# A change to a kernel

A Trainium2 kernel in raw Bass. Each change is traced through the code before it is run; then its result is given, and at the end why.

## The inputs

The reference program's inputs, by name, type and shape:

~~~text
x: float32 [8, 56, 128]
ctx_1024: float32 [8, 1500, 128]
L0_xattn_sa_ln_g: float32 [128]
L0_xattn_sa_ln_b: float32 [128]
L0_xattn_sa_in_w: float32 [384, 128]
L0_xattn_sa_in_b: float32 [384]
L0_xattn_sa_out_w: float32 [128, 128]
L0_xattn_sa_out_b: float32 [128]
L0_xattn_ca_q_ln_g: float32 [128]
L0_xattn_ca_q_ln_b: float32 [128]
L0_xattn_ca_kv_ln_g: float32 [128]
L0_xattn_ca_kv_ln_b: float32 [128]
L0_xattn_ca_in_w: float32 [384, 128]
L0_xattn_ca_in_b: float32 [384]
L0_xattn_ca_out_w: float32 [128, 128]
L0_xattn_ca_out_b: float32 [128]
L0_xattn_moe_ln_g: float32 [128]
L0_xattn_moe_ln_b: float32 [128]
L0_xattn_router_w: float32 [8, 128]
L0_xattn_router_b: float32 [8]
L0_xattn_e_fc1_w: float32 [8, 512, 128]
L0_xattn_e_fc1_b: float32 [8, 512]
L0_xattn_e_fc2_w: float32 [8, 128, 512]
L0_xattn_e_fc2_b: float32 [8, 128]
L1_xattn_Wq: float32 [128, 128]
L1_xattn_bq: float32 [128]
L1_xattn_Wk: float32 [128, 128]
L1_xattn_bk: float32 [128]
L1_xattn_Wv: float32 [128, 128]
L1_xattn_bv: float32 [128]
L1_xattn_Wo: float32 [128, 128]
L1_xattn_bo: float32 [128]
L1_xattn_ln_gamma: float32 [128]
L1_xattn_ln_beta: float32 [128]
~~~

## The kernel

This version passes the check below. Parts that the changes do not touch are left out, as marked.

~~~python
from contextlib import ExitStack
import numpy as np
import concourse.bass as bass
from concourse import mybir
ALU = mybir.AluOpType
ACT = mybir.ActivationFunctionType
AX = mybir.AxisListType
F32 = mybir.dt.float32
BF16 = mybir.dt.bfloat16
B, L, D, T = 8, 56, 128, 1500
H, DH = 16, 8
E, DFF = 8, 512
# ... lines 13 to 24 left out
KC = 125
NCH = T // KC
STEPS = NCH
HSTEP = STEPS // 2
TPAD = KC * (NCH - 1) + 128
THIRD = T // 3
CPT = NCH // 3
VW = 9
VCOLS = 160
# ... lines 34 to 52 left out
def spread_tiles(own, per):
    tiles = [(0, j) for j in range(TILES - own, TILES)] + [(1, j) for j in range(TILES)]
    assert sum(map(sum, per)) == len(tiles)
    dealt = iter(tiles)
    return [[[next(dealt) for _ in range(count)] for count in step] for step in per]
STEP_TILES = [spread_tiles(0, per) for per in STEP_TILES]
FIRST_TILES = spread_tiles(TILES - START_TILES, FIRST_TILES)
OWN_MX_STEP, NEXT_MX_STEP = 2, 8
FIRST_OWN_MX_STEP, FIRST_NEXT_MX_STEP = 4, 8
VALUE_STEPS, LAST_VALUE_STEPS = (0, 4, 8), tuple(range(0, STEPS, 2))
# ... lines 63 to 76 stand in the diff
        self.par = c % 2
        self.u = c if it is None else it * 2 + c
    def __add__(self, d):
        return Unit(self.s, self.it, self.c + d)
    def exists(self):
        return 0 <= self.c < B
    def later(self, d):
        g = B * self.s + self.c + d
        return Unit(g // B, None, g % B) if g < 2 * B else None
    def first(self):
# ... lines 87 to 103 left out
    def count(self, per, off):
        base = (B * self.s + self.c) * per + off
        return base if self.it is None else self.it * (2 * per) + base
# ... lines 107 to 112 left out
def wait(eng, sem, value):
    if not isinstance(value, int) or value > 0:
        eng.wait_ge(sem, value)
# ... lines 116 to 120 left out
OUT_MISC = (1, 3, 4)
def token_tiles(n):
    return range(TT) if n < 2 else range(HT * (n % 2), HT * (n % 2 + 1))
def build_kernel(nc, x_in, ctx_in, ctxT_in, watt_in, vec_in, rows_in, rwT_in, w1T_in, w2T_in, b2_in,
                 ident_in, mask_in, out):
    with ExitStack() as ctx:
        def sb(name, shape, dt=F32):
            return ctx.enter_context(nc.sbuf_tensor(name, shape, dt))
        def sem(name):
            return ctx.enter_context(nc.semaphore(name))
        ST = ctx.enter_context(nc.psum_tensor("ST", [128, 2, 2, 512], F32))
        SM = ctx.enter_context(nc.psum_tensor("SM", [128, 2, 512], F32))
        PO = ctx.enter_context(nc.psum_tensor("PO", [128, 512], F32))
        MI = ctx.enter_context(nc.psum_tensor("MI", [128, 512], F32))
        MX = [ST[0:MROWS * 4, k % 2, 0, 4 * PC:4 * PC + L].bitcast(BF16) for k in (NEXT_MX_STEP, OWN_MX_STEP)]
        MX_APART = MI[0:MROWS * 4, 0:L].bitcast(BF16)
# ... lines 137 to 142 stand in the diff
        rwT = sb("rwT", [128, E])
        b2 = sb("b2", [E, 128])
        xt = sb("xt", [TP, TT, D])
        xn = sb("xn", [TP, TT, D])
        hT = sb("hT", [128, N])
        xstat = sb("xstat", [TP, TT, 6])
        xmv = sb("xmv", [TP, TT, 2])
        xvar = sb("xvar", [TP, TT])
        xrstd = sb("xrstd", [TP, TT])
        half_neg = sb("half_neg", [128, 16])
# ... lines 153 to 160 left out
        kf = sb("kf", [128, T])
        kr = sb("kr", [128, T])
        ksplit = [sb(f"ksplit{i}", [128, 3, T], BF16) for i in range(2)]
        kst = [sb(f"kst{i}", [KROWS, PAIRS, TPAD], BF16) for i in range(2)]
        cxs = sb("cxs", [128, 2 * NCH * D])
        cx = [cxs[0:KC, NCH * D * i:NCH * D * (i + 1)].rearrange("p (c d) -> p c d", d=D) for i in range(2)]
        cstat = sb("cstat", [KC, NCH, 6])
        cmv = [sb(f"cmv{i}", [KC, NCH, 2]) for i in range(2)]
        cvar = [sb(f"cvar{i}", [KC, NCH]) for i in range(2)]
        crstd = [sb(f"crstd{i}", [KC, NCH]) for i in range(2)]
        xT = [sb(f"xT{i}", [128, T]) for i in range(2)]
        vaug = [sb(f"vaug{i}", [KC, NCH, VCOLS]) for i in range(2)]
# ... lines 173 to 189 left out
        wabs = sb("wabs", [128, 4])
        mean_w = sb("mean_w", [128, 128])
        gam = sb("gam", [128, 4])
# ... lines 193 to 208 left out
        K_BANKS = (ST[:, 0, 0], ST[:, 0, 1], MI)
        def tile_bank(j, banks):
            if j % banks < banks - 2:
                return ST[0:PC, 1, j % banks, 0:THIRD]
            return SM[0:PC, j % 2, 0:THIRD]
# ... lines 214 to 218 left out
            return vec[:, WB * layer + 2:WB * layer + 3]
        def ln_vec(n, which):
            at = 3 * WB + 2 * n + which
            return vec[:, at:at + 1]
        LN_SA, LN_CAQ, LN_CAKV, LN_MOE, LN_L1 = range(N_LN)
        X_LN = (LN_SA, LN_CAQ, LN_MOE, LN_MOE, LN_L1, LN_L1)
        B1_AT = 3 * WB + 2 * N_LN
        ld_mask, ld_rows, ld_member = sem("ld_mask"), sem("ld_rows"), sem("ld_member")
        ld_x, ld_vec, ld_w, ld_ones = sem("ld_x"), sem("ld_vec"), sem("ld_w"), sem("ld_ones")
        ld_ctx = [sem(f"ld_ctx{i}") for i in range(2)]
# ... lines 229 to 235 stand in the diff
            sem("lnt_full"), sem("hT_ready"), sem("qp_full"), sem("qf_ready"), sem("q1_ready"),
            sem("qr_ready"), sem("q2_ready"), sem("q3_ready"))
        qall_loaded = sem("qall_loaded")
        op_full, x_added = sem("op_full"), sem("x_added")
        sa_qp_full, sa_q, sa_kp_full, sa_k, sa_qbd, sa_vp_full, sa_v_evac, sa_sm_full, sa_max, sa_sub = (
            sem("sa_qp_full"), sem("sa_q"), sem("sa_kp_full"), sem("sa_k"), sem("sa_qbd"), sem("sa_vp_full"),
            sem("sa_v_evac"), sem("sa_sm_full"), sem("sa_max"), sem("sa_sub"))
        sa_exp, sa_tp_full, sa_pt, sa_pv, sa_po, sa_pot, sa_rden, sa_norm, sa_ont, sa_att = (
            sem("sa_exp"), sem("sa_tp_full"), sem("sa_pt"), sem("sa_pv"), sem("sa_po"), sem("sa_pot"),
            sem("sa_rden"), sem("sa_norm"), sem("sa_ont"), sem("sa_att"))
        wabs_ready, gam_full, gam_ready, thr_ready, tern1, tern2, tern3, wq_ready = (
            sem("wabs_ready"), sem("gam_full"), sem("gam_ready"), sem("thr_ready"), sem("tern1"), sem("tern2"),
            sem("tern3"), sem("wq_ready"))
        cstat_ready, cmv_ready, cvar_ready, crstd_ready, cn_ready = (
            sem("cstat_ready"), sem("cmv_ready"), sem("cvar_ready"), sem("crstd_ready"), sem("cn_ready"))
        xt_full, xt_evac, kp_full, k_evac, kr_done, k2_done, k3_done, vp_full, v_evac = (
            sem("xt_full"), sem("xt_evac"), sem("kp_full"), sem("k_evac"), sem("kr_done"), sem("k2_done"),
            sem("k3_done"), sem("vp_full"), sem("v_evac"))
        kst_loaded = [[sem(f"kst_loaded{h}{p}") for p in range(2)] for h in range(2)]
        qst_ready, sm_full, sm_red, nmx_ready, m1_ready, mparts_ready, mx_full, mx_evac = (
            sem("qst_ready"), sem("sm_full"), sem("sm_red"), sem("nmx_ready"), sem("m1_ready"),
            sem("mparts_ready"), sem("mx_full"), sem("mx_evac"))
        q_placed = [[sem(f"q_placed{h}{p}") for p in range(2)] for h in range(2)]
        shift_loaded = [[sem(f"shift_loaded{h}{p}") for p in range(2)] for h in range(2)]
        st_full, exp_done, pv_done, po_evac, pot_full, rden_ready, norm_done, ont_full, ont_evac = (
            sem("st_full"), sem("exp_done"), sem("pv_done"), sem("po_evac"), sem("pot_full"),
            sem("rden_ready"), sem("norm_done"), sem("ont_full"), sem("ont_evac"))
        rt_full, lg_ready, cmp_ready, rank_ready, gexp_in, gexp_done, gate_step, gates_ready = (
            sem("rt_full"), sem("lg_ready"), sem("cmp_ready"), sem("rank_ready"),
            sem("gexp_in"), sem("gexp_done"), sem("gate_step"), sem("gates_ready"))
        gt_full, gT_ready, b2_full, b2_added = sem("gt_full"), sem("gT_ready"), sem("b2_full"), sem("b2_added")
        fc1_full, gelu_done, fc2_step, expert_added = (
            sem("fc1_full"), sem("gelu_done"), sem("fc2_step"), sem("expert_added"))
        stored = sem("stored")
        block = ctx.enter_context(nc.Block())
        @block.sync
        def _(sp):
# ... lines 273 to 275 left out
            sp.dma_start(watt[:], watt_in.rearrange("l w i o -> i l w o")).then_inc(ld_w, 16)
            def load_ctx(n):
                if n.it is not None or n.c >= 2:
                    sp.wait_ge(xt_full, (n + -2).count(3, 3))
                src = ctx_in[bass.ds(n.u, 1)].rearrange("a (p c) d -> (a p) c d", c=NCH)
# ... lines 281 to 307 left out
            sp.wait_ge(padded, 1)
# ... lines 309 to 312 left out
            def restack(n, half):
# ... lines 314 to 317 left out
                for t in range(TERMS):
                    sp.dma_start(kst[n.par][t:SROWS:TERMS, 4 * half:4 * half + 4, 0:T],
                                 ksplit[n.par][64 * half:64 * half + 64, K_PART[t], :]
# ... lines 321 to 355 left out
            u0, u1 = Unit(0, None, 0), Unit(0, None, 1)
            load_ctx(Unit(0, None, 2))
            load_ctx(Unit(0, None, 3))
            restack(u0, 0)
            restack(u0, 1)
            load_qall(0)
            place(u1, 0)
            restack(u1, 0)
# ... lines 364 to 380 left out
        def _(pool):
            nc.gpsimd.memset(half_neg[:], -0.5)
            nc.gpsimd.memset(euler[:], float(np.e))
            nc.gpsimd.memset(mean_w[:], 1.0 / (D * D))
# ... lines 385 to 389 left out
            last.then_inc(padded, 1)
            def spread_q(b):
                pool.wait_ge(sa_q, 1)
                wait(pool, sa_sm_full, b - 1)
# ... lines 394 to 401 left out
            def ctx_rstd(n):
                pool.wait_ge(cvar_ready, n.count(1, 1))
                nc.gpsimd.tensor_tensor(crstd[n.par][:], cvar[n.par][:], half_neg[0:KC, 0:NCH], ALU.pow).then_inc(crstd_ready, 1)
            def ctx_normalise(n, thirds=range(3)):
                pool.wait_ge(crstd_ready, n.count(1, 1))
                for i in thirds:
                    for c in range(CPT * i, CPT * (i + 1)):
                        last = nc.gpsimd.tensor_scalar(cx[n.par][:, c], cx[n.par][:, c], cmv[n.par][:, c, 0:1],
                                                       crstd[n.par][:, c:c + 1], ALU.subtract, ALU.mult)
                    last.then_inc(cn_ready, 1)
            def k_rest(n, i):
                wait(pool, k3_done, n.count(3, i - 2))
                pool.wait_ge(k_evac, n.count(6, 2 * i + 2))
# ... lines 415 to 420 stand in the diff
                                        ALU.subtract).then_inc(k3_done, 1)
            def gates_exp(h):
                pool.wait_ge(gexp_in, h + 1)
                t = slice(HT * h, HT * (h + 1))
                nc.gpsimd.tensor_tensor(gates[:, t], euler[:, t], lg[:, t], ALU.pow).then_inc(gexp_done, 1)
            def k_parts(n, ln_unit, between=None):
                k_rest(n, 0)
                k_rest(n, 1)
                if between is not None:
# ... lines 430 to 434 left out
                if ln_unit is not None:
                    ctx_rstd(ln_unit)
            def window(n):
# ... lines 438 to 444 left out
                if n.s == 0 and (n + 4).exists():
                    ctx_rstd(n + 4)
                if n.s == 0 and n.c == 5:
                    token_rstd(2)
                if n.s == 1 and n.c == 0:
                    token_rstd(5)
            pool.wait_ge(padded, 1)
            token_rstd(0)
            u0, u1 = Unit(0, None, 0), Unit(0, None, 1)
            pool.wait_ge(ld_mask, 16)
# ... lines 455 to 464 stand in the diff
                    ctx_rstd(u0 + 2)
                if i in (4, 5, 6):
                    ctx_normalise(u1, (i - 4,))
                if i in (9, 10):
                    ctx_normalise(u0 + 2, (i - 9,))
                for kind, unit, third in SA_PIECES.get(i - 1, ()):
                    if kind == "k":
                        k_rest(u0, third)
                for kind, unit, third in SA_PIECES.get(i - 3, ()):
                    if kind == "k":
                        k_third_part(u0, third)
            token_rstd(1)
            ctx_normalise(u0 + 2, (2,))
            k_parts(u1, None)
            ctx_rstd(u0 + 3)
# ... lines 480 to 485 left out
        def _(act):
            def evac_sa_v():
                for i in range(2):
                    act.wait_ge(sa_vp_full, i + 1)
                    if i == 0:
                        act.wait_ge(v_ones, 1)
# ... lines 492 to 494 left out
            def evac_xT(n, thirds=range(3)):
                for i in thirds:
                    act.wait_ge(xt_full, n.count(3, i + 1))
                    if i == 0 and (n.it is not None or n.c >= 2):
                        act.wait_ge(vp_full, (n + -2).count(3, 3))
                    nc.scalar.activation(xT[n.par][:, THIRD * i:THIRD * (i + 1)], MI[:, 0:THIRD], ACT.Identity,
                                         bias=ln_vec(LN_CAKV, 1), scale=ln_vec(LN_CAKV, 0)).then_inc(xt_evac, 1)
            def evac_k(n, i, bank=MI):
                act.wait_ge(kp_full, n.count(3, i + 1))
                if i == 0:
# ... lines 505 to 510 stand in the diff
                                     bias=bias_k(n.s + 1)).then_inc(k_evac, 1)
            def evac_v(n, i):
                act.wait_ge(vp_full, n.count(3, i + 1))
                if i == 0:
                    if n.s == 0 and n.c < 2:
                        act.wait_ge(v_ones, 2)
                    else:
                        act.wait_ge(pv_done, (n + -2).count(STEPS, STEPS))
                dst = vaug[n.par][:, CPT * i:CPT * (i + 1), 0:H * VW].rearrange(
                    "k b (h c) -> k b h c", c=VW)[:, :, :, 0:DH]
                nc.scalar.activation(dst, MI[0:KC, :].rearrange("k (b h c) -> k b h c", b=CPT, c=DH),
                                     ACT.Copy).then_inc(v_evac, 1)
            def evac_mx(n, half):
# ... lines 524 to 527 left out
                bank = MX_APART if n.s == 1 and n.c == 0 and half == 0 else MX[half]
                nc.scalar.activation(mrow[:, half, :], bank, ACT.Copy
# ... lines 530 to 534 left out
            def exp_step(n, k):
                act.wait_ge(st_full, n.count(STEPS, k + 1))
                wait(act, pv_done, n.count(STEPS, k + 1 - PTB))
                nc.scalar.activation(PT[:, k % PTB], ST[:, k % 2, :, 0:4 * PC], ACT.Exp, scale=SCALE
                                     ).then_inc(exp_done, 1)
            def evac_po(n):
                act.wait_ge(pv_done, n.count(STEPS, STEPS))
                nc.scalar.activation(po[:], PO[:, 0:2 * PC], ACT.Copy).then_inc(po_evac, 1)
            def evac_on(n, bank=OT):
                act.wait_ge(ld_vec, 16)
                act.wait_ge(ont_full, n.count(1, 1))
                nc.scalar.activation(attnT[:, bass.ds(n.u * L, L)], bank, ACT.Identity,
# ... lines 547 to 578 left out
            nc.scalar.activation(identb[:], ident[:], ACT.Copy).then_inc(identb_ready, 1)
            act.wait_ge(ld_vec, 16)
            act.wait_ge(sa_kp_full, 1)
            nc.scalar.activation(k_sa[:], PO[:, 0:N], ACT.Identity, bias=bias_k(0)).then_inc(sa_k, 1)
            evac_sa_v()
            u0, u1 = Unit(0, None, 0), Unit(0, None, 1)
# ... lines 585 to 590 left out
            for i in range(SA_STEPS):
                pieces = SA_PIECES.get(i, ())
# ... lines 593 to 599 left out
                if 0 <= i - 1 < B:
                    b = i - 1
                    act.wait_ge(sa_tp_full, b + 1)
                    wait(act, sa_pv, b - 1)
# ... lines 604 to 607 left out
                if 0 <= i - 2 < B:
                    b = i - 2
                    act.wait_ge(sa_pv, b + 1)
                    wait(act, sa_pot, b)
                    nc.scalar.activation(po[:], PO[:, 0:2 * PC], ACT.Copy).then_inc(sa_po, 1)
                if len(pieces) > 1:
                    evac_piece(*pieces[1])
            for i in range(3):
                evac_k(u1, i, K_BANKS[i])
# ... lines 617 to 619 left out
            def gelu(h, i):
                g = CHUNKS * h + i
                act.wait_ge(fc1_full, g + 1)
                wait(act, fc2_step, g + 1 - CPE)
                nc.scalar.activation(h1[:, i % CPE], ST[:, 0, i % 2, 0:HN], ACT.Gelu,
                                     bias=vec[:, B1_AT + i:B1_AT + i + 1]).then_inc(gelu_done, 1)
            for h in range(2):
# ... lines 627 to 630 left out
                for i in range(CHUNKS):
                    if i + FC1_AHEAD < CHUNKS:
                        gelu(h, i + FC1_AHEAD)
                    if h == 0 and i == TAIL_FORTH:
                        evac_on(last, MI[:, 0:L])
# ... lines 636 to 642 left out
        def _(dve):
            def token_stats(n):
# ... lines 645 to 659 left out
                nc.vector.tensor_scalar(xvar[:, ts[0]:ts[-1] + 1], xmv[:, ts[0]:ts[-1] + 1, 1], EPS, None, ALU.add
                                        ).then_inc(xvar_ready, 1)
            def token_normalise(n):
                dve.wait_ge(xrstd_ready, n + 1)
                for t in token_tiles(n):
                    last = nc.vector.tensor_scalar(xn[:, t], xt[:, t], xmv[:, t, 0:1], xrstd[:, t:t + 1],
                                                   ALU.subtract, ALU.mult)
                last.then_inc(xn_ready, 1)
            def token_gain(n):
# ... lines 669 to 672 left out
                src = SM[:, 0, 0:N] if n < 2 else MI[:, 0:HN]
                nc.vector.tensor_scalar(hT[:, cols], src, ln_vec(X_LN[n], 0), ln_vec(X_LN[n], 1),
                                        ALU.mult, ALU.add).then_inc(hT_ready, 1)
            def split_q(n, parts=range(3)):
                c = slice(0, N) if n == 0 else slice(HN * (n - 1), HN * n)
                src, layer = (SM[:, 0, 0:N], 1) if n == 0 else (MI[:, 0:HN], 2)
                if 0 in parts:
# ... lines 680 to 682 left out
                    nc.vector.tensor_scalar(qf[:, c], src, bias_q(layer), None, ALU.add).then_inc(qf_ready, 1)
                    dve.wait_ge(qf_ready, n + 1)
                    nc.vector.tensor_copy(qsplit[:, 0, c], qf[:, c]).then_inc(q1_ready, 1)
                if 1 in parts:
                    dve.wait_ge(q1_ready, n + 1)
                    nc.vector.tensor_tensor(qr[:, c], qf[:, c], qsplit[:, 0, c], ALU.subtract).then_inc(qr_ready, 1)
                    dve.wait_ge(qr_ready, n + 1)
                    nc.vector.tensor_copy(qsplit[:, 1, c], qr[:, c]).then_inc(q2_ready, 1)
                if 2 in parts:
                    dve.wait_ge(q2_ready, n + 1)
                    nc.vector.tensor_tensor(qsplit[:, 2, c], qr[:, c], qsplit[:, 1, c], ALU.subtract
                                            ).then_inc(q3_ready, 1)
            def ctx_stats(n, chunks):
                if chunks[0] == 0:
                    dve.wait_ge(ld_ctx[n.par], n.par_count(16, 16))
                for c in chunks:
                    last = nc.vector.bn_stats(cstat[:, c], cx[n.par][:, c])
                if chunks[-1] == NCH - 1:
                    last.then_inc(cstat_ready, 1)
            def ctx_aggregate(n):
                for c in range(NCH):
                    last = nc.vector.bn_aggr(cmv[n.par][:, c], cstat[:, c])
                last.then_inc(cmv_ready, 1)
                dve.wait_ge(cmv_ready, n.count(1, 1))
                nc.vector.tensor_scalar(cvar[n.par][:], cmv[n.par][:, :, 1], EPS, None, ALU.add).then_inc(cvar_ready, 1)
            def ctx_normalise(n, thirds=range(3)):
                dve.wait_ge(crstd_ready, n.count(1, 1))
                for i in thirds:
                    for c in range(CPT * i, CPT * (i + 1)):
                        last = nc.vector.tensor_scalar(cx[n.par][:, c], cx[n.par][:, c], cmv[n.par][:, c, 0:1],
# ... lines 713 to 721 stand in the diff
                                        ALU.max).then_inc(sm_red, 1)
            def max_parts(n, half):
                dve.wait_ge(sm_red, n.count(TILES, TILES // 2 * (half + 1)))
                nc.vector.tensor_reduce(nmx[:], mxp[:, 4 * half:4 * half + 4], AX.X, ALU.max, negate=True
                                        ).then_inc(nmx_ready, 1)
                wait(dve, mx_full, n.count(2, half))
                dve.wait_ge(nmx_ready, n.count(2, half + 1))
                nc.vector.tensor_copy(mparts[:, 0], nmx[:]).then_inc(m1_ready, 1)
                dve.wait_ge(m1_ready, n.count(2, half + 1))
                nc.vector.tensor_tensor(mparts[:, 1], nmx[:], mparts[:, 0], ALU.subtract).then_inc(mparts_ready, 1)
# ... lines 732 to 750 left out
            def normalise_unit(n):
                normalise(MI, pot_full, rden_ready, norm_done, n.count(1, 1), n.count(1, 1), n.par)
            def add_projection(n):
# ... lines 754 to 756 left out
                bank = MI if n in OUT_MISC else PO
                nc.vector.tensor_tensor(xt[:, t], xt[:, t],
                                        bank[0:TP, 0:D * len(ts)].rearrange("p (t d) -> p t d", d=D),
                                        ALU.add).then_inc(x_added, 1)
            def router_ranks(h):
# ... lines 762 to 766 left out
                nc.vector.tensor_tensor(lg[:, t], MI[0:TP, 0:HT * E].rearrange("p (t e) -> p t e", t=HT), rb, ALU.add
# ... lines 768 to 774 left out
                nc.vector.tensor_reduce(top[:, 0, t], lg[:, t], AX.X, ALU.max).then_inc(cmp_ready, 1)
# ... lines 776 to 780 left out
                nc.vector.tensor_tensor(both, both, eq, ALU.add).then_inc(cmp_ready, 1)
                dve.wait_ge(cmp_ready, 3 * h + 3)
                nc.vector.tensor_reduce(rank[:, t], cmp[:, 0, t], AX.X, ALU.add)
                nc.vector.tensor_tensor(lg[:, t], lg[:, t], top[:, 0, t].unsqueeze(2).broadcast_to([TP, HT, E]),
                                        ALU.subtract).then_inc(gexp_in, 1)
                dve.wait_ge(gexp_in, h + 1)
                nc.vector.tensor_scalar(rank[:, t], rank[:, t], 1.5, None, ALU.is_lt).then_inc(rank_ready, 1)
            def router_gates(h):
# ... lines 789 to 793 left out
                nc.vector.tensor_reduce(top[:, 1, t], gates[:, t], AX.X, ALU.add).then_inc(gate_step, 1)
# ... lines 795 to 799 left out
            def copy_gates(h):
                dve.wait_ge(gt_full, h + 1)
                nc.vector.tensor_copy(gT[:, HN * h:HN * (h + 1)], MI[0:E, 0:HN]).then_inc(gT_ready, 1)
            def add_b2(h):
                t = slice(HT * h, HT * (h + 1))
                dve.wait_ge(b2_full, h + 1)
                nc.vector.tensor_tensor(xt[:, t], xt[:, t], MI[0:TP, 0:HT * D].rearrange("p (t d) -> p t d", d=D),
                                        ALU.add).then_inc(b2_added, 1)
            def add_expert(h, e):
# ... lines 809 to 812 left out
                wait(dve, expert_added, E * h + e)
                for t in range(HT):
                    tile = HT * h + t
                    last = nc.vector.scalar_tensor_tensor(
                        out=xt[:, tile], in0=ST[0:TP, 1, e % 2, D * t:D * (t + 1)], scalar=gates[:, tile, e:e + 1],
                        in1=xt[:, tile], op0=ALU.mult, op1=ALU.add)
                last.then_inc(expert_added, 1)
            def ternary_weights(m):
                if m == 0:
                    dve.wait_ge(gam_ready, 1)
                    nc.vector.tensor_scalar(thr[:, 0], gam[:], EPS, 0.5, ALU.add, ALU.mult)
                    nc.vector.tensor_scalar(thr[:, 1], gam[:], EPS, -0.5, ALU.add, ALU.mult).then_inc(thr_ready, 1)
                if 1 <= m <= 4:
                    w = m - 1
                    dve.wait_ge(thr_ready, 1)
                    nc.vector.tensor_scalar(wt[:, 0, w], watt[:, 2, w], thr[:, 0, w:w + 1], None, ALU.is_gt)
                    nc.vector.tensor_scalar(wt[:, 1, w], watt[:, 2, w], thr[:, 1, w:w + 1], None, ALU.is_lt
                                            ).then_inc(tern1, 1)
                if m == 5:
                    dve.wait_ge(tern1, 4)
                    nc.vector.tensor_tensor(wt[:, 0], wt[:, 0], wt[:, 1], ALU.subtract).then_inc(tern2, 1)
                if 6 <= m <= 9:
                    w = m - 6
                    dve.wait_ge(tern2, 1)
                    nc.vector.scalar_tensor_tensor(out=wt[:, 1, w], in0=wt[:, 0, w], scalar=gam[:, w:w + 1],
                                                   in1=watt[:, 2, w], op0=ALU.mult, op1=ALU.subtract).then_inc(tern3, 1)
                if m == 10:
                    dve.wait_ge(tern3, 4)
                    nc.vector.tensor_tensor(watt[:, 2], watt[:, 2], wt[:, 1], ALU.add).then_inc(wq_ready, 1)
            def window(n):
# ... lines 843 to 846 left out
                for k in range(STEPS):
# ... lines 848 to 850 left out
                        if k == 0 and not n.first():
                            max_parts(n, 1)
                    if nxt.exists():
                        for ahead, j in tiles[1:]:
                            reduce_tile(n + ahead, j)
                            if not ahead and j == TILES - 1:
                                max_parts(n, 1)
                        if (1, TILES // 2 - 1) in tiles:
                            max_parts(nxt, 0)
                    if k == BACK_STEP and (n + -1).exists():
# ... lines 861 to 866 stand in the diff
                        add_projection(1)
                    if n.s == 0 and (n.c, k) == (5, 11):
                        token_stats(2)
                    if n.s == 0 and (n.c, k) == (6, 9):
                        token_normalise(2)
                    if n.s == 0 and (n.c, k) == LN_AT:
                        token_gain(2)
                    if n.s == 0 and (n.c, k) == (7, 0):
                        router_ranks(0)
                    if n.s == 0 and (n.c, k) == (7, 5):
# ... lines 877 to 886 left out
                        split_q(2, (SPLIT2_AT.index((n.c, k)),))
                    if n.s == 1 and (n.c, k) == (7, 5):
                        add_projection(3)
                    if n.s == 1 and (n.c, k) == (7, 11):
                        add_projection(4)
                    if ln_unit is not None:
                        if k in (5, 6, 7, 8):
                            ctx_stats(ln_unit, range(3 * (k - 5), 3 * (k - 4)))
                        if k == 10:
                            dve.wait_ge(cstat_ready, ln_unit.count(1, 1))
# ... lines 897 to 917 stand in the diff
                    wait(dve, sa_sub, i)
                    scores = SM[0:PC, 0, 0:N].rearrange("q (p k) -> q p k", p=PAIRS)
                    nc.vector.tensor_reduce(nmx_sa[:], scores, AX.X, ALU.max, negate=True).then_inc(sa_max, 1)
                    dve.wait_ge(sa_max, i + 1)
                    wait(dve, sa_tp_full, i - 1)
                    nc.vector.tensor_tensor(p_sa[:, i % 2], scores,
                                            nmx_sa[:].unsqueeze(2).broadcast_to([PC, PAIRS, L]), ALU.add
                                            ).then_inc(sa_sub, 1)
                if 0 <= i - 3 < B:
                    normalise(SM[:, 1], sa_pot, sa_rden, sa_norm, i - 2, i - 2, (i - 3) % 2)
                for kind, unit, third in SA_PIECES.get(i - 2, ()):
# ... lines 929 to 941 stand in the diff
                    ctx_stats(u0 + 2, every)
# ... lines 943 to 948 stand in the diff
            ctx_stats(u0 + 3, range(5))
            token_gain(1)
            split_q(0)
            ctx_stats(u0 + 3, range(5, NCH))
            dve.wait_ge(cstat_ready, (u0 + 3).count(1, 1))
            ctx_aggregate(u0 + 3)
            first = u0
            place_q(first, 0)
            for j in range(START_TILES):
# ... lines 958 to 1006 left out
        def _(pe):
            mm = nc.tensor.matmul
            def misc_free(prev):
                if prev is not None:
                    pe.wait_ge(*prev)
            def transpose_tokens(n, prev=None):
                misc_free(prev)
                pe.wait_ge(xn_ready, n + 1)
                for i, t in enumerate(token_tiles(n)):
                    bank = SM[:, 0] if n < 2 else MI
                    last = nc.tensor.transpose(bank[:, TP * i:TP * (i + 1)], xn[:, t], ident[0:TP, 0:TP])
                last.then_inc(lnt_full, 1)
                return hT_ready, n + 1
            def project_q(n, ln, prev=None):
                misc_free(prev)
                pe.wait_ge(hT_ready, ln + 1)
                if n == 0:
                    mm(SM[:, 0, 0:N], watt[:, 1, 0], hT[:], start=True, stop=True).then_inc(qp_full, 1)
                else:
                    mm(MI[:, 0:HN], watt[:, 2, 0], hT[:, HN * (n - 1):HN * n], start=True, stop=True
                       ).then_inc(qp_full, 1)
                return qf_ready, n + 1
            def project_out(n, done, prev=None):
                misc_free(prev)
                layer = OUT_LAYER[n]
                bank = MI if n in OUT_MISC else PO
                for i, t in enumerate(OUT_PARTS[n]):
                    tile = bank[0:TP, D * i:D * (i + 1)]
                    mm(tile, ones_row[:], rows[0:1, D * layer:D * (layer + 1)], start=True, stop=False)
                    if i == 0:
                        pe.wait_ge(*done)
                    last = mm(tile, attnT[:, TP * t:TP * (t + 1)], watt[:, layer, 3], start=False, stop=True)
                last.then_inc(op_full, 1)
                return x_added, n + 1
            def router(h, prev):
                misc_free(prev)
                pe.wait_ge(hT_ready, 3 + h)
                for t in range(HT):
                    at = HN * h + TP * t
                    last = mm(MI[0:TP, E * t:E * (t + 1)], hT[:, at:at + TP], rwT[:], start=True, stop=True)
                last.then_inc(rt_full, 1)
                return lg_ready, h + 1
            def transpose_gates(h, prev):
                misc_free(prev)
                pe.wait_ge(gates_ready, h + 1)
                for t in range(HT):
                    last = nc.tensor.transpose(MI[0:E, TP * t:TP * (t + 1)], gates[:, HT * h + t], ident[0:TP, 0:TP])
                last.then_inc(gt_full, 1)
                return gT_ready, h + 1
            def project_b2(h, prev):
                misc_free(prev)
                for t in range(HT):
                    at = HN * h + TP * t
                    last = mm(MI[0:TP, D * t:D * (t + 1)], gT[:, at:at + TP], b2[:], start=True, stop=True)
                last.then_inc(b2_full, 1)
                return b2_added, h + 1
            def transpose_ctx(n, i, prev):
                misc_free(prev)
                pe.wait_ge(cn_ready, n.count(3, i + 1))
                for c in range(CPT):
                    last = nc.tensor.transpose(MI[:, KC * c:KC * (c + 1)], cx[n.par][:, CPT * i + c],
# ... lines 1068 to 1070 left out
            def project_k(n, i, prev, bank=MI):
                misc_free(prev)
# ... lines 1073 to 1076 left out
                mm(bank[:, 0:THIRD], watt[:, n.s + 1, 1], xT[n.par][:, THIRD * i:THIRD * (i + 1)],
                   start=True, stop=True).then_inc(kp_full, 1)
                return k_evac, n.count(6, 2 * i + 2)
            def project_v(n, i, prev):
                misc_free(prev)
                if i == 0 and n.s == 0:
                    pe.wait_ge(xt_evac, n.count(3, 3))
                for c in range(CPT):
                    at = KC * (CPT * i + c)
                    last = mm(MI[0:KC, D * c:D * (c + 1)], xT[n.par][:, at:at + KC], watt[:, n.s + 1, 2],
# ... lines 1087 to 1092 stand in the diff
                return last
            def transpose_max(n, half):
                if n.first() and half == 0:
                    pe.wait_ge(identb_ready, 1)
                pe.wait_ge(mparts_ready, n.count(2, half + 1))
                bank = MX_APART if n.s == 1 and n.c == 0 and half == 0 else MX[half]
                nc.tensor.transpose(bank, mparts[:].rearrange("q m p -> q (m p)"),
                                    identb[0:PC, 0:PC]).then_inc(mx_full, 1)
            def transpose_po(back):
                rows_of = ident[:].rearrange("k (p x) -> k p x", x=32)
                for half in range(2):
                    for hh in range(2):
                        at = 4 * VW * (2 * half + hh)
                        last = mm(back[0:L, at:at + 4 * VW], po[:, PC * half + L * hh:PC * half + L * (hh + 1)],
# ... lines 1107 to 1109 left out
            def output_back(n, prev):
                misc_free(prev)
                pe.wait_ge(po_evac, n.count(1, 1))
                transpose_po(MI).then_inc(pot_full, 1)
                return norm_done, n.count(1, 1)
            def output_forth(n, bank=OT):
                pe.wait_ge(norm_done, n.count(1, 1))
                mm(bank, on[:, n.par].rearrange("q h d -> q (h d)"), ident[0:L, 0:L], start=True, stop=True
                   ).then_inc(ont_full, 1)
            def scores(n, k):
# ... lines 1120 to 1122 left out
                wait(pe, exp_done, n.count(STEPS, k - 1))
                for cc in range(2):
                    at = KC * (2 * (k % HSTEP) + cc)
                    for p in range(4):
                        last = mm(ST[:, k % 2, cc, PC * p:PC * (p + 1)], kst[n.par][:, 4 * half + p, at:at + 128],
# ... lines 1128 to 1141 left out
            def max_tile(n, j, banks=2):
# ... lines 1143 to 1148 left out
                wait(pe, sm_red, n.count(TILES, j + 1 - banks))
                at = THIRD * (j % 3)
                mm(tile_bank(j, banks), qst[n.par][0:SROWS, j // 3], kst[n.par][0:SROWS, j // 3, at:at + THIRD],
                   start=True, stop=True).then_inc(sm_full, 1)
            def values(n, k):
                half = k // HSTEP
                pe.wait_ge(exp_done, n.count(STEPS, k + 1))
                if k == 0:
                    wait(pe, po_evac, n.count(1, 0))
                if k < HSTEP:
                    pe.wait_ge(v_evac, n.count(3, (2 * k + 1) // CPT + 1))
                for cc in range(2):
                    c = 2 * (k % HSTEP) + cc
                    for p in range(4):
                        at = 2 * VW * (4 * half + p)
                        last = mm(PO[32 * p:32 * p + 32, PC * half:PC * (half + 1)], vaug[n.par][:, c, at:at + 32],
# ... lines 1165 to 1167 left out
            def window(n, prev):
                nxt, k_unit, prv = n.later(1), n.later(2), n + -1
                ln_unit = n + 3 if n.s == 0 and (n + 3).exists() else None
                for k in range(STEPS):
# ... lines 1172 to 1174 left out
                        max_tile(n + ahead, j)
                    for of, past in n.values(k):
                        values(of, past)
                    for ahead, j in middle:
                        max_tile(n + ahead, j)
                    if 0 <= k - K_STEP < 3 and k_unit is not None:
                        if k_unit.s == 1 and k_unit.c == 0 and k == K_STEP:
                            pe.wait_ge(wq_ready, 1)
                        prev = project_k(k_unit, k - K_STEP, prev)
                    if k == BACK_STEP and prv.exists():
# ... lines 1185 to 1190 stand in the diff
                        prev = project_out(1, (ont_evac, B // 2), prev)
                    if n.s == 0 and (n.c, k) == LN_AT:
                        prev = transpose_tokens(2, prev)
                    if n.s == 0 and (n.c, k) == ROUTER_AT:
                        prev = router(0, prev)
                    if n.s == 0 and (n.c, k) == GATES_AT:
                        prev = transpose_gates(0, prev)
                    if n.s == 0 and (n.c, k) == B2_AT:
                        prev = project_b2(0, prev)
                    if n.s == 1 and (n.c, k) == LN5_AT:
                        prev = transpose_tokens(5, prev)
                    if n.s == 1 and (n.c, k) == Q2_AT:
                        prev = project_q(2, 5, prev)
                    if n.s == 1 and (n.c, k) == (7, 3):
                        prev = project_out(3, (ont_evac, B + B // 2), prev)
                    if n.s == 1 and (n.c, k) == (7, 10):
                        prev = project_out(4, (ont_evac, B + B - 2), prev)
                    for ahead, j in back:
                        max_tile(n + ahead, j)
                return prev
            def run_pass(s, prev):
# ... lines 1212 to 1218 stand in the diff
            pe.wait_ge(hT_ready, 1)
            mm(MI[:, 0:N], watt[:, 0, 0], hT[:], start=True, stop=True).then_inc(sa_qp_full, 1)
            mm(PO[:, 0:N], watt[:, 0, 1], hT[:], start=True, stop=True).then_inc(sa_kp_full, 1)
            for i in range(2):
                for c in range(4):
                    b = 4 * i + c
# ... lines 1225 to 1235 stand in the diff
                    return transpose_ctx(n, third, prev)
                return project_k(n, third, prev)
            for i in range(SA_STEPS):
                pieces = SA_PIECES.get(i, ())
                if i < B:
                    pe.wait_ge(sa_qbd, i + 1)
                    if i == 0:
                        pe.wait_ge(sa_k, 1)
                    wait(pe, sa_sub, i)
                    for p in range(PAIRS):
                        last = mm(SM[0:PC, 0, L * p:L * (p + 1)],
# ... lines 1247 to 1252 stand in the diff
                    b = i - 1
                    pe.wait_ge(sa_exp, b + 1)
                    if b == 0:
                        pe.wait_ge(sa_v_evac, 2)
                    wait(pe, sa_pt, b - 1)
                    for p in range(PAIRS):
                        last = nc.tensor.transpose(ST[0:L, b % 2, p // 4, PC * (p % 4):PC * (p % 4 + 1)],
                                                   p_sa[:, b % 2, p], ident[0:PC, 0:PC])
                    last.then_inc(sa_tp_full, 1)
                if 0 <= i - 4 < B:
# ... lines 1263 to 1270 left out
                if 0 <= i - 2 < B:
# ... lines 1272 to 1275 left out
                    wait(pe, sa_po, b)
                    for p in range(PAIRS):
                        half, q = p // 4, p % 4
                        last = mm(PO[32 * q:32 * q + 32, PC * half:PC * (half + 1)],
# ... lines 1280 to 1285 left out
                if 0 <= i - 3 < B:
                    b = i - 3
                    pe.wait_ge(sa_po, b + 1)
                    wait(pe, sa_norm, b)
                    transpose_po(SM[:, 1]).then_inc(sa_pot, 1)
            pe.wait_ge(ld_rows, 48)
            project_out(0, (sa_att, B))
            prev = project_k_apart(u1, prev)
            transpose_tokens(1)
            pe.wait_ge(padded, 1)
            pe.wait_ge(ld_ones, 32)
            project_q(0, 1)
            for j in range(START_TILES):
                max_tile(u0, j, banks=4)
                if j in (1, 4, 7):
                    prev = project_v(u0, j // 3, prev)
                if j in (10, 13, 16):
                    prev = transpose_ctx(u0 + 2, (10, 13, 16).index(j), prev)
                if j == TILES // 2 + 3:
                    transpose_max(u0, 0)
            prev = run_pass(0, prev)
            last, v0 = Unit(0, None, B - 1), Unit(1, None, 0)
            def fc1(h, i):
# ... lines 1309 to 1317 left out
                mm(ST[:, 0, i % 2, 0:HN], w1s[i // CPE][:, D * (i % CPE):D * (i % CPE + 1)], hT[:, HN * h:HN * (h + 1)],
                   start=True, stop=True).then_inc(fc1_full, 1)
            def fc2(h, i):
                e, c = i // CPE, i % CPE
                pe.wait_ge(gelu_done, CHUNKS * h + i + 1)
                if c == 0:
                    wait(pe, expert_added, E * h + e - 1)
                for t in range(HT):
                    mm_of = mm(ST[0:TP, 1, e % 2, D * t:D * (t + 1)], h1[:, c, TP * t:TP * (t + 1)], w2s[e][:, c],
# ... lines 1327 to 1332 left out
            for i in range(CHUNKS):
# ... lines 1334 to 1338 left out
                if i == TAIL_FORTH:
                    output_forth(last, MI[:, 0:L])
# ... lines 1341 to 1353 left out
            for i in range(CHUNKS):
# ... lines 1355 to 1363 left out
                if i == V0_MAX:
                    misc_free(prev)
# ... lines 1366 to 1381 left out
def kernel(**inputs):
# ... lines 1383 to 1401 left out
    before = np.tril(np.ones((E, E), np.float32), -1)
    arrays = {
# ... lines 1404 to 1406 left out
        "watt": np.stack(weights),
# ... lines 1408 to 1427 left out
~~~

## The check

Each version is built for the chip and then run in the instruction-level simulator with its race detector on. The run must end, and the outputs must be finite and agree with the reference within bounds. A version can fail by a data race, a semaphore race, a deadlock, NaN or inf, wrong values, a read of memory that it has not written, or a refusal by the build. The simulator fills memory that was never written with NaN and refuses most reads of bytes that still belong to an earlier tile.

## Change 1, to the kernel above

~~~diff
--- before.py
+++ after.py
@@ -63,14 +63,15 @@
 OUT_AT, LN_AT, ROUTER_AT, GATES_AT, B2_AT = (5, 10), (6, 10), (6, 11), (7, 9), (7, 11)
 LN5_AT, Q2_AT = (0, 10), (1, 10)
 SPLIT2_AT = ((1, 11), (2, 0), (2, 1))
+WABS_AT, GAM_AT = (3, 3), (3, 8)
 TERNARY_AT = ((4, 5), (4, 6), (4, 7), (4, 9), (4, 10), (4, 11), (5, 4), (5, 5), (5, 6), (5, 7), (5, 9))
 TAIL_BACK, TAIL_FORTH, TAIL_OUT, TAIL_LN, TAIL_ROUTER, TAIL_GATES, TAIL_B2 = 1, 3, 5, 9, 11, 18, 20
 TAIL_EXP, V0_PLACE = 15, 10
 V0_LN, V0_Q, V0_MAX = 4, 6, 21
 V0_TILES = {i: ((2 * (i - 13), 2 * (i - 13) + 1) if i < 19 else (i - 7,)) for i in range(13, CHUNKS - 1)}
 SA_STEPS = B + 4
-SA_PIECES = {1: (("t", 0, 0), ("t", 0, 1)), 2: (("t", 0, 2),), 3: (("k", 0, 0),), 4: (("k", 0, 1),),
-             5: (("k", 0, 2),), 7: (("t", 1, 0),), 8: (("t", 1, 1),), 9: (("t", 1, 2),)}
+SA_PIECES = {2: (("t", 0, 0), ("t", 0, 1)), 3: (("t", 0, 2),), 4: (("k", 0, 0),), 5: (("k", 0, 1),),
+             6: (("k", 0, 2),), 7: (("t", 1, 0),), 8: (("t", 1, 1),), 9: (("t", 1, 2),)}
 class Unit:
     def __init__(self, s, it, c):
         self.s, self.it, self.c = s, it, c
@@ -137,6 +138,7 @@
         OT = ST[:, FORTH_STEP % 2, 1, 4 * PC:4 * PC + L]
         ident = sb("ident", [128, 128])
         identb = sb("identb", [128, 128], BF16)
+        steady = sb("steady", [128, 256], BF16)
         vec = sb("vec", [128, 3 * WB + 2 * N_LN + E * CPE])
         rows = sb("rows", [TP, 3 * D + E + E * E])
         watt = sb("watt", [128, 3, 4, 128])
@@ -229,7 +231,7 @@
         ld_xT = [sem(f"ld_xT{i}") for i in range(2)]
         ld_exp = [sem(f"ld_exp{i}") for i in range(E)]
         padded, v_ones = sem("padded"), sem("v_ones")
-        identb_ready = sem("identb_ready")
+        identb_ready, steady_ready = sem("identb_ready"), sem("steady_ready")
         xstat_ready, xmv_ready, xvar_ready, xrstd_ready, xn_ready = (
             sem("xstat_ready"), sem("xmv_ready"), sem("xvar_ready"), sem("xrstd_ready"), sem("xn_ready"))
         lnt_full, hT_ready, qp_full, qf_ready, q1_ready, qr_ready, q2_ready, q3_ready = (
@@ -415,6 +417,7 @@
                 c = slice(THIRD * i, THIRD * (i + 1))
                 nc.gpsimd.tensor_tensor(kr[:, c], kf[:, c], ksplit[n.par][:, 0, c], ALU.subtract).then_inc(kr_done, 1)
             def k_third_part(n, i):
+                pool.wait_ge(kr_done, n.count(3, i + 1))
                 pool.wait_ge(k2_done, n.count(3, i + 1))
                 c = slice(THIRD * i, THIRD * (i + 1))
                 nc.gpsimd.tensor_tensor(ksplit[n.par][:, 2, c], kr[:, c], ksplit[n.par][:, 1, c],
@@ -455,10 +458,10 @@
             spread_q(0)
             spread_q(1)
             for i in range(SA_STEPS):
+                if i == 0:
+                    ctx_rstd(u0)
                 if i + 2 < B:
                     spread_q(i + 2)
-                if i == 0:
-                    ctx_rstd(u0)
                 if i == 3:
                     ctx_rstd(u1)
                 if i == 8:
@@ -505,6 +508,7 @@
                     for half in range(2):
                         wait(act, kst_loaded[half][n.par], n.par_count(16 * TERMS, 0))
                 wait(act, kr_done, n.count(3, i - 2))
+                wait(act, k2_done, n.count(3, i - 2))
                 c = slice(THIRD * i, THIRD * (i + 1))
                 nc.scalar.activation(kf[:, c], bank[:, 0:THIRD], ACT.Identity, bias=bias_k(n.s + 1)).then_inc(k_evac, 1)
                 nc.scalar.activation(ksplit[n.par][:, 0, c], bank[:, 0:THIRD], ACT.Identity,
@@ -713,9 +717,10 @@
                                                        crstd[n.par][:, c:c + 1], ALU.subtract, ALU.mult)
                     last.then_inc(cn_ready, 1)
             def k_second_part(n, i):
-                dve.wait_ge(kr_done, n.count(3, i + 1))
+                dve.wait_ge(k_evac, n.count(6, 2 * i + 2))
                 c = slice(THIRD * i, THIRD * (i + 1))
-                nc.vector.tensor_copy(ksplit[n.par][:, 1, c], kr[:, c]).then_inc(k2_done, 1)
+                nc.vector.tensor_tensor(ksplit[n.par][:, 1, c], kf[:, c], ksplit[n.par][:, 0, c], ALU.subtract
+                                        ).then_inc(k2_done, 1)
             def reduce_tile(n, j, banks=2):
                 dve.wait_ge(sm_full, n.count(TILES, j + 1))
                 nc.vector.tensor_reduce(mxp[:, j // 3, j % 3:j % 3 + 1], tile_bank(j, banks), AX.X,
@@ -861,6 +866,12 @@
                         normalise_unit(n + -1)
                     if 0 <= k - K_STEP - 1 < 3 and k_unit is not None:
                         k_second_part(k_unit, k - K_STEP - 1)
+                    if n.s == 0 and (n.c, k) == WABS_AT:
+                        nc.vector.tensor_reduce(wabs[:], watt[:, 2], AX.X, ALU.add, apply_absolute_value=True
+                                                ).then_inc(wabs_ready, 1)
+                    if n.s == 0 and (n.c, k) == GAM_AT:
+                        dve.wait_ge(gam_full, 1)
+                        nc.vector.tensor_copy(gam[:], MI[:, 0:4]).then_inc(gam_ready, 1)
                     if n.s == 0 and (n.c, k) in TERNARY_AT:
                         ternary_weights(TERNARY_AT.index((n.c, k)))
                     if n.s == 0 and (n.c, k) == OUT_AT:
@@ -897,21 +908,17 @@
                             ctx_aggregate(ln_unit)
             every = range(NCH)
             u0, u1 = Unit(0, None, 0), Unit(0, None, 1)
+            nc.vector.memset(steady[:], 1.0).then_inc(steady_ready, 1)
             nc.vector.memset(vaug_sa[:], 1.0).then_inc(v_ones, 1)
             token_stats(0)
             token_normalise(0)
             token_gain(0)
-            for buf in vaug:
-                last = nc.vector.memset(buf[:], 1.0)
-            last.then_inc(v_ones, 1)
             dve.wait_ge(ld_mask, 16)
             dve.wait_ge(sa_qp_full, 1)
             nc.vector.tensor_scalar(q_sa[:], MI[:, 0:N], bias_q(0), None, ALU.add).then_inc(sa_q, 1)
             ctx_stats(u0, every)
             dve.wait_ge(cstat_ready, u0.count(1, 1))
             ctx_aggregate(u0)
-            nc.vector.tensor_reduce(wabs[:], watt[:, 2], AX.X, ALU.add, apply_absolute_value=True
-                                    ).then_inc(wabs_ready, 1)
             for i in range(SA_STEPS):
                 if i < B:
                     dve.wait_ge(sa_sm_full, i + 1)
@@ -929,13 +936,12 @@
                     if kind == "k":
                         k_second_part(u0, third)
                 if i == 0:
-                    dve.wait_ge(gam_full, 1)
-                    nc.vector.tensor_copy(gam[:], MI[:, 0:4]).then_inc(gam_ready, 1)
+                    ctx_stats(u1, range(5))
+                if i == 1:
                     ctx_normalise(u0, (0, 1))
-                if i == 1:
+                    ctx_stats(u1, range(5, NCH))
+                if i == 2:
                     ctx_normalise(u0, (2,))
-                    ctx_stats(u1, every)
-                if i == 2:
                     dve.wait_ge(cstat_ready, u1.count(1, 1))
                     ctx_aggregate(u1)
                 if i == 6:
@@ -943,6 +949,9 @@
                 if i == 7:
                     dve.wait_ge(cstat_ready, (u0 + 2).count(1, 1))
                     ctx_aggregate(u0 + 2)
+            for buf in vaug:
+                last = nc.vector.memset(buf[:], 1.0)
+            last.then_inc(v_ones, 1)
             add_projection(0)
             token_stats(1)
             token_normalise(1)
@@ -1087,6 +1096,11 @@
                               start=True, stop=True)
                 last.then_inc(vp_full, 1)
                 return v_evac, n.count(3, i + 1)
+            def mean_weights(prev):
+                misc_free(prev)
+                pe.wait_ge(wabs_ready, 1)
+                mm(MI[:, 0:4], mean_w[:], wabs[:], start=True, stop=True).then_inc(gam_full, 1)
+                return gam_ready, 1
             def project_k_apart(n, prev):
                 for i in range(3):
                     last = project_k(n, i, prev, K_BANKS[i])
@@ -1185,6 +1199,8 @@
                         prev = output_back(prv, prev)
                     if 0 <= k - V_STEP < 3 and nxt is not None:
                         prev = project_v(nxt, k - V_STEP, prev)
+                    if n.s == 0 and (n.c, k) == GAM_AT:
+                        prev = mean_weights(prev)
                     if 0 <= k - CTX_STEP < 3 and ln_unit is not None:
                         prev = transpose_ctx(ln_unit, k - CTX_STEP, prev)
                     if n.s == 0 and (n.c, k) == OUT_AT:
@@ -1212,7 +1228,12 @@
                 for c in range(B):
                     prev = window(Unit(s, None, c), prev)
                 return prev
+            def keep_busy(bank, count):
+                for _ in range(count):
+                    mm(bank[:, 256:512], steady[:, 0:128], steady[:], start=True, stop=True)
             u0, u1 = Unit(0, None, 0), Unit(0, None, 1)
+            pe.wait_ge(steady_ready, 1)
+            keep_busy(PO, 28)
             pe.wait_ge(ld_x, 32)
             transpose_tokens(0)
             pe.wait_ge(ld_w, 16)
@@ -1225,11 +1246,7 @@
                     last = mm(ST[0:L, 0, i, D * c:D * (c + 1)], hT[:, L * b:L * (b + 1)], watt[:, 0, 2],
                               start=True, stop=True)
                 last.then_inc(sa_vp_full, 1)
-            pe.wait_ge(sa_q, 1)
-            pe.wait_ge(wabs_ready, 1)
-            pe.wait_ge(padded, 1)
-            mm(MI[:, 0:4], mean_w[:], wabs[:], start=True, stop=True).then_inc(gam_full, 1)
-            prev = (gam_ready, 1)
+            prev = (sa_q, 1)
             def piece(kind, unit, third, prev):
                 n = Unit(0, None, unit)
                 if kind == "t":
@@ -1247,6 +1264,8 @@
                                   qbd[:, i % 2, 2 * p:2 * p + 2].rearrange("n h q -> n (h q)"),
                                   k_sa[:, L * i:L * (i + 1)], start=True, stop=True)
                     last.then_inc(sa_sm_full, 1)
+                    if i < 2:
+                        keep_busy(SM[:, 1], 8)
                 if pieces:
                     prev = piece(*pieces[0], prev)
                 if 0 <= i - 1 < B:
~~~

### Trace

1. Hunks in order.
   - WABS_AT=(3,3) and GAM_AT=(3,8) are new. SA_PIECES moves u0's "t" pieces to steps 2,2,3 and its "k" pieces to 4,5,6.
   - `steady` [128,256] BF16 is new, with semaphore `steady_ready`.
   - Pool `k_third_part` gains a wait on kr_done. Pool issues `ctx_rstd(u0)` before `spread_q(2)`.
   - ACT `evac_k` gains a wait on k2_done.
   - DVE `k_second_part` computes kf − ksplit[0] into ksplit[1], waiting on k_evac instead of kr_done.
   - wabs, gam and the mean_w matmul (bank MI) move into window 3.
   - The vaug memsets move behind the SA loop. The u1 statistics are spread over steps 0 and 1, and u0's normalise moves to steps 1 and 2.
   - PE gains `keep_busy` on PO[:,256:512] and SM[:,1,256:512]. Its waits on sa_q, wabs_ready and padded are removed, and `prev = (sa_q, 1)`.

2. SBUF and semaphores. `steady` is 512 bytes per partition and one semaphore is added. The total cannot be formed from the printed lines, and the growth is small.

3. First keep_busy. `memset(steady[:], 1.0).then_inc(steady_ready, 1)` is the writer, and PE waits `steady_ready, 1` before reading `steady`. The operands are bf16 [128,128] and [128,256], and the output is 256 fp32 columns (1 KiB) inside bank PO, which is legal. The next PO user is PE's `mm(PO[:, 0:N]...)` with N=448 and start=True. The Trainium skill's TensorE page says matmuls start and complete in program order, so the overlap in columns 256 to 447 is overwritten in order. No reader of PO exists before sa_kp_full. Closed.

4. Second keep_busy, i=0 and i=1 only, in bank SM[:,1]. Can a DVE or ACT access be in flight there? DVE touches SM[:,1] through `normalise(SM[:, 1], sa_pot, ...)` only for i−3≥0, behind sa_pot, and PE writes that bank with `transpose_po(SM[:, 1])` at i=3. DVE's reads at i=0 and 1 are of SM[0:PC,0], another bank. transpose_po's columns end at 36·3+36=144, below 256. The bits set in columns 256 to 511 do not reach them. Closed.

5. Removed PE waits. MI holds the query projection read by DVE's q_sa op. The first MI writer is now the piece at i=2, which receives `prev=(sa_q,1)`, presumably consumed by `misc_free`. In addition, sa_qbd at i=0 depends on `pool.wait_ge(sa_q, 1)` in spread_q. padded: does project_out(0) read a Pool-written constant before the remaining `pe.wait_ge(padded, 1)`? Pool issues spread_q only after its own `pool.wait_ge(padded, 1)`, and PE waits sa_qbd at every i<8. That orders any such constant. mean_w is read in window 3, after PE's explicit padded wait. Closed.

6. v_ones. vaug_sa's memset gives 1, which evac_sa_v waits for. The vaug memsets give 2 after the loop. `evac_v` for n.c<2 waits for 2. project_v(u0) comes in the START_TILES loop, after project_k_apart and the others. Does DVE need any V result earlier? The DVE lines between (add_projection(0), token_stats(1), token_gain(1), split_q(0)) come after the memset, so no cycle forms. The values matmuls read vaug only behind v_evac. Closed.

7. The split arithmetic. k_second_part(n,i) reads kf and ksplit[0] in third i. Both come from evac_k, two increments per third, and the wait is `n.count(6, 2*i+2)`: u0 gives 2,4,6 and u1 gives 8,10,12. The value is bf16(kf−k1), the same quantity as the rounded copy of kr. Pool still forms kr and subtracts ksplit[1] behind k2_done and kr_done.
   WAR on kf: evac_k(n,i) overwrites third i, now also read for unit n−1 by that unit's k_second_part i. Its k2_done count is 3(u−1)+i+1 = 3u+i−2, exactly the new `n.count(3, i - 2)`. For u1: 1,2,3. For u0 the values are −2,−1,0, which `wait` skips.
   WAR on ksplit[n.par][:,1] against restack's DMA of unit n−2: ACT waited both kst_loaded semaphores at i=0 before k_evac could rise. Closed.
   WAR on kr: DVE no longer reads it. Pool rewrites it behind k3_done i−2. Closed.

8. Progress through the SA steps. With k pieces at 4,5,6: Pool k_rest at i=5,6,7, DVE k_second at 6,7,8, Pool k_third at 7,8,9, all below SA_STEPS=12.
   - DVE i=6 needs k_evac 2 from ACT about i=4.
   - Pool i=7 needs k2_done 1 from DVE i=6.
   - Pool i=8 ctx_rstd(u0+2) needs the DVE i=7 aggregate.
   - DVE never waits on a Pool step later than its own here. evac_k(u1) after the loop needs k2_done 1,2,3, present by DVE i=8.
   No cycle.

9. Context statistics. cstat is one buffer for all units. ctx_aggregate(u0) waits cmv_ready 1 before its cvar op, so its cstat reads are finished before `ctx_stats(u1, range(5))` at i=0. Chunks 5 to 11 at i=1 carry the cstat_ready increment, and i=2 waits for it. Normalise thirds 0,1 of u0 run at DVE i=1. PE's t pieces 0,1 sit at i=2, and third 2 is normalised at DVE i=2 and transposed at PE i=3. Could DVE i=2 wait on PE's t piece? It waits sa_sm_full 3, issued by PE i=2 before the pieces, and sa_tp_full 1, from PE i=1. PE reaches i=2 scores after sa_sub 2, from DVE i=1 before its normalise. Pool's ctx_rstd(u0) needs cvar_ready 1 from before the loop, so spread_q(2) behind it is only delayed. ctx_rstd(u1) at Pool i=3 needs DVE i=2. Pool normalises u1 at 4,5,6 for pieces at 7,8,9. Load of u0+2 waits xt_full 3, reached at PE i=3, and DVE needs it at i=6. Closed.

10. wabs at (3,3) reads watt[:,2], which changes only at ternary m=10, at (5,9). DVE passed sa_qp_full, behind PE's ld_w wait, so the weights are there. mean_weights at PE (3,8) waits wabs_ready, incremented by DVE five steps earlier. gam is copied at DVE (3,8), and ternary m=0 at (4,5) waits gam_ready.

11. MI order and deadlock at (3,8). mean_weights takes and returns `prev`, so the bank is exclusive. DVE reduces its step-8 tiles, then waits gam_full. PE issues `back` tiles after mean_weights. If an MI user follows within PE step 8 (transpose_ctx) it waits gam_ready while DVE may wait for a back tile, which would be a cycle. The same arises if BACK_STEP is 8. CTX_STEP and BACK_STEP are in lines left out. Twelve steps hold K, V and context thirds plus one output_back, ten in all, so two spare steps can exist. (3,8) could be one of them, but the printed lines do not decide it. No fault is established.

12. Weighing. Every changed buffer has a matching wait. The riskiest new access is DVE's read of kf against ACT's rewrite, closed by `wait(act, k2_done, n.count(3, i - 2))`. What remains open is the unseen step placement around (3,8), a possible deadlock. The forecast is that this version passes.

Verdict before the run: it passes the check (chance of passing: 82 in 100).

### Result

The version passed the check. It also gave the right result on a Trainium2 chip.

## Why change 1 passed

A near version failed with a data race:

~~~text
RaceCondition: Single-core race (core 0)
READ(kr) without proper synchronization with prior op WRITE(kr) which is Pool instruction #34, but this READ is only synchronized with Pool instructions through #24.
Prior Instruction I-541 :  PL TensorTensor wait:S[k_evac]>=2 out=[dt.float32@kr_set:[[1500, 128], [1, 500]]] in=[dt.float32@kf_set:[[1500, 128], [1, 500]], dt.bfloat16@ksplit0_set:[[4500, 128], [1, 500]]] op=AluOpType.subtract  update:S[kr_done]++1
[cut]
~~~

From that version to this one:

~~~diff
--- before.py
+++ after.py
@@ -418,4 +418,5 @@
                 nc.gpsimd.tensor_tensor(kr[:, c], kf[:, c], ksplit[n.par][:, 0, c], ALU.subtract).then_inc(kr_done, 1)
             def k_third_part(n, i):
+                pool.wait_ge(kr_done, n.count(3, i + 1))
                 pool.wait_ge(k2_done, n.count(3, i + 1))
                 c = slice(THIRD * i, THIRD * (i + 1))
~~~

The easiest place to break was Pool reading back its own `kr`. `k_rest` writes `kr` and increments kr_done. `k_third_part` later reads `kr` on the same engine.

Before the change the order came indirectly: `k_second_part` waited on kr_done before raising k2_done, so Pool's wait on k2_done covered the write too. Change 1 makes `k_second_part` wait on k_evac and read `kf`, so k2_done no longer says anything about `kr`. The added `pool.wait_ge(kr_done, n.count(3, i + 1))` restores the order.

The near version lacks only that line. Its message names the unordered write: I-541, a Pool subtract from `kf` and `ksplit0` into `kr` over columns 0 to 499, updating kr_done. The READ(kr) is synchronised only through Pool #24, while the write is Pool #34. The printed code makes the reader `k_third_part` for u0, third 0.

The deciding rule comes from the message: Pool issue order does not count as synchronisation. The Trainium skill's GPSIMD page requires a wait where a different core wrote the partitions. Here both operands cover the same 128 partitions, so that page does not by itself establish harm on the chip. The near version on a chip is not run.

The trace in hindsight. Step 7 decided it by checking the new split, saying Pool works "behind k2_done and kr_done". It never says that k2_done stopped covering the `kr` write, so the added wait's purpose is left unexplained. The pass settles the doubt in step 11 about a cycle at (3,8): none occurs. Step 5 rested on left-out lines for how sa_qbd is raised and which constants need `padded`, and its "presumably consumed" was a guess, though the printed `transpose_ctx` calls `misc_free(prev)`. Step 11 rested on the unprinted CTX_STEP and BACK_STEP.

To carry over. When a consumer's wait is moved to an earlier producer, list every other access that relied on its semaphore for indirect order, including a Pool instruction that reads what an earlier Pool instruction wrote, and check that each is still ordered by a wait, its own or through another engine, or by an explicit drain.
